# Gated layer: packing of the edge products into PSUM, the edge weight layout, and the home of the message accumulator

A Trainium2 kernel in raw Bass, reviewed for correctness before it was run.

## The reference

~~~python
import numpy as np
import jax
import jax.numpy as jnp
def _softmax(x, axis=-1):
    return jax.nn.softmax(x, axis=axis)
def _gelu(x):
    return jax.nn.gelu(x, approximate=True)
def _silu(x):
    return jax.nn.silu(x)
def _sigmoid(x):
    return jax.nn.sigmoid(x)
def _layernorm(x, axis=-1, eps=1e-05):
    m = jnp.mean(x, axis=axis, keepdims=True)
    v = jnp.var(x, axis=axis, keepdims=True)
    return (x - m) / jnp.sqrt(v + eps)
def _scatter_add(tgt, idx, src, axis=0):
    return tgt.at[idx].add(src)
def _segment_sum(src, seg, n):
    return jax.ops.segment_sum(src, seg, n)
kernel_name = 'mk_gnn_preln_d4_gnn_r32_91e867'
def setup_inputs(seed: int=0):
    np.random.seed(seed)
    _w = jnp.asarray
    def _rec_inputs():
        import jax
        import jax.numpy as jnp
        _gk = jax.random.key(seed)
        x = -0.0001006 + 1 * jax.random.normal(jax.random.fold_in(_gk, 1), (3125, 96), jnp.float32)
        src = jax.random.randint(jax.random.fold_in(_gk, 2), (100000,), 0, 3125, jnp.int32)
        dst = jnp.minimum((3125 * jax.random.uniform(jax.random.fold_in(_gk, 3), (100000,)) ** 2.0).astype(jnp.int32), 99999)
        _o = jnp.argsort(dst, stable=True)
        src = src[_o]
        dst = dst[_o]
        edge_attr_32 = 0.000196303 + 1.00016 * jax.random.normal(jax.random.fold_in(_gk, 11), (100000, 32), jnp.float32)
        edge_attr_96 = 5.93493e-05 + 1.00006 * jax.random.normal(jax.random.fold_in(_gk, 12), (100000, 96), jnp.float32)
        return (x, src, dst, edge_attr_32, edge_attr_96)
    x, src, dst, edge_attr_32, edge_attr_96 = _rec_inputs()
    def _L0_gnn_setup():
        import jax, jax.numpy as jnp
        import numpy as np
        K = 10
        ALPHA = 0.1
        BETA = 0.9
        N_NODES = 50000
        N_EDGES = 25000
        D_FEAT = 96
        key = jax.random.key(seed)
        k1, k2, k3 = jax.random.split(key, 3)
        x = jax.random.normal(k1, (N_NODES, D_FEAT), dtype=jnp.float32)
        row = jax.random.randint(k2, (N_EDGES,), 0, N_NODES, dtype=jnp.int64)
        col = jax.random.randint(k3, (N_EDGES,), 0, N_NODES, dtype=jnp.int64)
        edge_index = jnp.stack([row, col], axis=0)
        return {'x': x, 'edge_index': edge_index}
    _L0_gnn_all = _L0_gnn_setup()
    _L0_gnn_in = {k: v for k, v in _L0_gnn_all.items() if k in ()}
    del _L0_gnn_all
    def _L1_gnn_setup():
        import jax, jax.numpy as jnp
        import numpy as np
        N_NODES = 50000
        N_EDGES = 25000
        NUM_FEATURES = 96
        HIDDEN = 96
        def _glorot(key, fan_in, fan_out):
            s = np.sqrt(6.0 / (fan_in + fan_out)).astype(np.float32)
            return jax.random.uniform(key, (fan_in, fan_out), minval=-s, maxval=s, dtype=jnp.float32)
        def _gcn_conv(x, src, dst, W, b):
            n = x.shape[0]
            h = x @ W
            deg = jax.ops.segment_sum(jnp.ones_like(dst, dtype=h.dtype), dst, num_segments=n) + 1.0
            dinv = jax.lax.rsqrt(deg)
            norm = dinv[src] * dinv[dst]
            agg = jax.ops.segment_sum(h[src] * norm[:, None], dst, num_segments=n)
            return agg + h * (dinv * dinv)[:, None] + b
        key = jax.random.key(seed)
        ks = jax.random.split(key, 8)
        x = jax.random.normal(ks[0], (N_NODES, NUM_FEATURES), dtype=jnp.float32)
        edge_index = jax.random.randint(ks[1], (2, N_EDGES), 0, N_NODES, dtype=jnp.int64)
        return {'x': x, 'W1': _glorot(ks[2], NUM_FEATURES, HIDDEN), 'b1': jnp.zeros((HIDDEN,), jnp.float32), 'W2': _glorot(ks[3], HIDDEN, HIDDEN), 'b2': jnp.zeros((HIDDEN,), jnp.float32), 'W3': _glorot(ks[4], HIDDEN, HIDDEN), 'b3': jnp.zeros((HIDDEN,), jnp.float32), 'edge_index': edge_index}
    _L1_gnn_all = _L1_gnn_setup()
    _L1_gnn_in = {k: v for k, v in _L1_gnn_all.items() if k in ('W1', 'b1', 'W2', 'b2', 'W3', 'b3')}
    del _L1_gnn_all
    def _L2_gnn_setup():
        import jax, jax.numpy as jnp
        import numpy as np
        N_NODES = 50000
        N_EDGES = 25000
        DIM = 96
        key = jax.random.key(seed)
        k = jax.random.split(key, 6)
        x = jax.random.normal(k[0], (N_NODES, DIM), dtype=jnp.float32)
        edge_index = jax.random.randint(k[1], (2, N_EDGES), 0, N_NODES, dtype=jnp.int64)
        edge_attr = jax.random.normal(k[2], (N_EDGES, DIM), dtype=jnp.float32)
        scale = 1.0 / np.sqrt(DIM)
        W1 = jax.random.normal(k[3], (DIM, DIM), dtype=jnp.float32) * scale
        b1 = jnp.zeros((DIM,), dtype=jnp.float32)
        W2 = jax.random.normal(k[4], (DIM, DIM), dtype=jnp.float32) * scale
        b2 = jnp.zeros((DIM,), dtype=jnp.float32)
        return {'x': x, 'edge_index': edge_index, 'edge_attr': edge_attr, 'W1': W1, 'b1': b1, 'W2': W2, 'b2': b2}
    _L2_gnn_all = _L2_gnn_setup()
    _L2_gnn_in = {k: v for k, v in _L2_gnn_all.items() if k in ('W1', 'b1', 'W2', 'b2')}
    del _L2_gnn_all
    def _L3_gnn_setup():
        import jax, jax.numpy as jnp
        import numpy as np
        N, E = (50000, 25000)
        ND, ED = (96, 32)
        def _gelu(x):
            return jax.nn.gelu(x, approximate=False)
        key = jax.random.key(seed)
        ks = jax.random.split(key, 16)
        s = lambda fan_in: 1.0 / np.sqrt(fan_in)
        inp = {'x': jax.random.normal(ks[0], (N, ND), jnp.float32), 'edge_index': jax.random.randint(ks[1], (2, E), 0, N, jnp.int32), 'edge_attr': jax.random.normal(ks[2], (E, ED), jnp.float32), 'mW1': jax.random.uniform(ks[3], (ND + ED, ND), jnp.float32, -s(ND + ED), s(ND + ED)), 'mb1': jnp.zeros((ND,), jnp.float32), 'mW2': jax.random.uniform(ks[4], (ND, ND), jnp.float32, -s(ND), s(ND)), 'mb2': jnp.zeros((ND,), jnp.float32), 'gW1': jax.random.uniform(ks[5], (ND + ED, ND), jnp.float32, -s(ND + ED), s(ND + ED)), 'gb1': jnp.zeros((ND,), jnp.float32), 'gW2': jax.random.uniform(ks[6], (ND, 1), jnp.float32, -s(ND), s(ND)), 'gb2': jnp.zeros((1,), jnp.float32), 'uW1': jax.random.uniform(ks[7], (2 * ND, ND), jnp.float32, -s(2 * ND), s(2 * ND)), 'ub1': jnp.zeros((ND,), jnp.float32), 'uW2': jax.random.uniform(ks[8], (ND, ND), jnp.float32, -s(ND), s(ND)), 'ub2': jnp.zeros((ND,), jnp.float32), 'ln_g': jnp.ones((ND,), jnp.float32), 'ln_b': jnp.zeros((ND,), jnp.float32)}
        return inp
    _L3_gnn_all = _L3_gnn_setup()
    _L3_gnn_in = {k: v for k, v in _L3_gnn_all.items() if k in ('mW1', 'mb1', 'mW2', 'mb2', 'gW1', 'gb1', 'gW2', 'gb2', 'uW1', 'ub1', 'uW2', 'ub2', 'ln_g', 'ln_b')}
    del _L3_gnn_all
    return {'x': x, 'src': src, 'dst': dst, 'edge_attr_32': edge_attr_32, 'edge_attr_96': edge_attr_96, 'L1_gnn_W1': _L1_gnn_in['W1'], 'L1_gnn_b1': _L1_gnn_in['b1'], 'L1_gnn_W2': _L1_gnn_in['W2'], 'L1_gnn_b2': _L1_gnn_in['b2'], 'L1_gnn_W3': _L1_gnn_in['W3'], 'L1_gnn_b3': _L1_gnn_in['b3'], 'L2_gnn_W1': _L2_gnn_in['W1'], 'L2_gnn_b1': _L2_gnn_in['b1'], 'L2_gnn_W2': _L2_gnn_in['W2'], 'L2_gnn_b2': _L2_gnn_in['b2'], 'L3_gnn_mW1': _L3_gnn_in['mW1'], 'L3_gnn_mb1': _L3_gnn_in['mb1'], 'L3_gnn_mW2': _L3_gnn_in['mW2'], 'L3_gnn_mb2': _L3_gnn_in['mb2'], 'L3_gnn_gW1': _L3_gnn_in['gW1'], 'L3_gnn_gb1': _L3_gnn_in['gb1'], 'L3_gnn_gW2': _L3_gnn_in['gW2'], 'L3_gnn_gb2': _L3_gnn_in['gb2'], 'L3_gnn_uW1': _L3_gnn_in['uW1'], 'L3_gnn_ub1': _L3_gnn_in['ub1'], 'L3_gnn_uW2': _L3_gnn_in['uW2'], 'L3_gnn_ub2': _L3_gnn_in['ub2'], 'L3_gnn_ln_g': _L3_gnn_in['ln_g'], 'L3_gnn_ln_b': _L3_gnn_in['ln_b']}
def reference(x, src, dst, edge_attr_32, edge_attr_96, L1_gnn_W1, L1_gnn_b1, L1_gnn_W2, L1_gnn_b2, L1_gnn_W3, L1_gnn_b3, L2_gnn_W1, L2_gnn_b1, L2_gnn_W2, L2_gnn_b2, L3_gnn_mW1, L3_gnn_mb1, L3_gnn_mW2, L3_gnn_mb2, L3_gnn_gW1, L3_gnn_gb1, L3_gnn_gW2, L3_gnn_gb2, L3_gnn_uW1, L3_gnn_ub1, L3_gnn_uW2, L3_gnn_ub2, L3_gnn_ln_g, L3_gnn_ln_b):
    import jax
    import jax.numpy as jnp
    def _L0_gnn_ref(x, edge_index):
        import jax, jax.numpy as jnp
        import numpy as np
        K = 10
        ALPHA = 0.1
        BETA = 0.9
        N_NODES = 50000
        N_EDGES = 25000
        D_FEAT = 96
        n = x.shape[0]
        row, col = (edge_index[0], edge_index[1])
        ones = jnp.ones((edge_index.shape[1],), dtype=x.dtype)
        deg_row = jnp.maximum(jax.ops.segment_sum(ones, row, num_segments=n), 1.0)
        deg_col = jnp.maximum(jax.ops.segment_sum(ones, col, num_segments=n), 1.0)
        w = jax.lax.rsqrt(deg_row[row] * deg_col[col])
        def spmm(feat):
            msg = feat[col] * w[:, None]
            return jax.ops.segment_sum(msg, row, num_segments=n)
        h = x
        out = h
        for _ in range(K):
            out = spmm(out) * BETA + h * ALPHA
        theta = BETA ** K + ALPHA * sum((BETA ** i for i in range(K)))
        return out / jnp.asarray(theta, dtype=x.dtype)
    def _L1_gnn_ref(x, W1, b1, W2, b2, W3, b3, edge_index):
        import jax, jax.numpy as jnp
        import numpy as np
        N_NODES = 50000
        N_EDGES = 25000
        NUM_FEATURES = 96
        HIDDEN = 96
        def _glorot(key, fan_in, fan_out):
            s = np.sqrt(6.0 / (fan_in + fan_out)).astype(np.float32)
            return jax.random.uniform(key, (fan_in, fan_out), minval=-s, maxval=s, dtype=jnp.float32)
        def _gcn_conv(x, src, dst, W, b):
            n = x.shape[0]
            h = x @ W
            deg = jax.ops.segment_sum(jnp.ones_like(dst, dtype=h.dtype), dst, num_segments=n) + 1.0
            dinv = jax.lax.rsqrt(deg)
            norm = dinv[src] * dinv[dst]
            agg = jax.ops.segment_sum(h[src] * norm[:, None], dst, num_segments=n)
            return agg + h * (dinv * dinv)[:, None] + b
        src, dst = (edge_index[0], edge_index[1])
        h = jax.nn.relu(_gcn_conv(x, src, dst, W1, b1))
        h = jax.nn.relu(_gcn_conv(h, src, dst, W2, b2))
        return _gcn_conv(h, src, dst, W3, b3)
    def _L2_gnn_ref(x, edge_index, edge_attr, W1, b1, W2, b2):
        import jax, jax.numpy as jnp
        import numpy as np
        N_NODES = 50000
        N_EDGES = 25000
        DIM = 96
        src = edge_index[0]
        dst = edge_index[1]
        msg = jax.nn.relu(x[src] + edge_attr)
        aggr = jax.ops.segment_sum(msg, dst, num_segments=x.shape[0])
        h = x + aggr
        h = jax.nn.relu(h @ W1 + b1) @ W2 + b2
        return x + jax.nn.relu(h)
    def _L3_gnn_ref(x, edge_index, edge_attr, mW1, mb1, mW2, mb2, gW1, gb1, gW2, gb2, uW1, ub1, uW2, ub2, ln_g, ln_b):
        import jax, jax.numpy as jnp
        import numpy as np
        N, E = (50000, 25000)
        ND, ED = (96, 32)
        def _gelu(x):
            return jax.nn.gelu(x, approximate=False)
        src, dst = (edge_index[0], edge_index[1])
        edge_input = jnp.concatenate([x[src], edge_attr], axis=-1)
        messages = _gelu(edge_input @ mW1 + mb1) @ mW2 + mb2
        gates = jax.nn.sigmoid(_gelu(edge_input @ gW1 + gb1) @ gW2 + gb2)
        aggregated = jax.ops.segment_sum(messages * gates, dst, num_segments=x.shape[0])
        combined = jnp.concatenate([x, aggregated], axis=-1)
        update = _gelu(combined @ uW1 + ub1) @ uW2 + ub2
        h = x + update
        mu = jnp.mean(h, axis=-1, keepdims=True)
        var = jnp.mean(jnp.square(h - mu), axis=-1, keepdims=True)
        return (h - mu) * jax.lax.rsqrt(var + 1e-05) * ln_g + ln_b
    edge_index = jnp.stack([src, dst])
    h = jnp.maximum(_layernorm(x, axis=-1), 0.0)
    x = x + _L0_gnn_ref(h, edge_index)
    h = jnp.maximum(_layernorm(x, axis=-1), 0.0)
    x = x + _L1_gnn_ref(h, L1_gnn_W1, L1_gnn_b1, L1_gnn_W2, L1_gnn_b2, L1_gnn_W3, L1_gnn_b3, edge_index)
    h = jnp.maximum(_layernorm(x, axis=-1), 0.0)
    x = x + _L2_gnn_ref(h, edge_index, edge_attr_96, L2_gnn_W1, L2_gnn_b1, L2_gnn_W2, L2_gnn_b2)
    h = jnp.maximum(_layernorm(x, axis=-1), 0.0)
    x = x + _L3_gnn_ref(h, edge_index, edge_attr_32, L3_gnn_mW1, L3_gnn_mb1, L3_gnn_mW2, L3_gnn_mb2, L3_gnn_gW1, L3_gnn_gb1, L3_gnn_gW2, L3_gnn_gb2, L3_gnn_uW1, L3_gnn_ub1, L3_gnn_uW2, L3_gnn_ub2, L3_gnn_ln_g, L3_gnn_ln_b)
    return x
_drawn_inputs = setup_inputs
def setup_inputs(seed=0):
    import zlib
    import numpy as np
    out = dict(_drawn_inputs(seed))
    spreads = {'L1_gnn_b1': (0.0, 0.396),
     'L1_gnn_b2': (0.0, 0.1),
     'L1_gnn_b3': (0.0, 0.1),
     'L2_gnn_b1': (0.0, 2.0),
     'L2_gnn_b2': (0.0, 2.0),
     'L3_gnn_mb1': (0.0, 2.0),
     'L3_gnn_mb2': (0.0, 2.0),
     'L3_gnn_gb1': (0.0, 2.0),
     'L3_gnn_ub1': (0.0, 2.0),
     'L3_gnn_ub2': (0.0, 2.0),
     'L3_gnn_ln_g': (1.0, 0.6),
     'L3_gnn_ln_b': (0.0, 0.8)}
    factors = {'edge_attr_32': 8.0,
     'L3_gnn_mW1': 3.134,
     'L3_gnn_mW2': 2.917,
     'L3_gnn_gW1': 8.0,
     'L3_gnn_gW2': 22.192}
    for name, (base, spread) in spreads.items():
        noise = np.random.default_rng([zlib.crc32(name.encode()), seed]).standard_normal(out[name].shape)
        drawn = base * np.exp(spread * noise) if base else spread * noise
        out[name] = jnp.asarray(drawn.astype(out[name].dtype))
    for name, factor in factors.items():
        out[name] = (out[name] * factor).astype(out[name].dtype)
    return out
~~~

## The kernel before

This version failed with a data race:

~~~text
PsumBankConflict: PSUM bank conflict (core 0): PE WRITE(gate_sums) and the earlier DVE WRITE(gate_sums) both use PSUM bank 7, partitions 0-31, and nothing orders them: the earlier instruction is DVE instruction #2779 and engine PE is only synchronized with DVE instructions through #2778. Two engines may not access one 2048-byte PSUM bank within the same 32-partition quadrant at the same time, reads included and whether or not their bytes overlap (here partitions 0-96 on DVE and 0-127 on PE): the bank is one single-ported RAM per partition and the hardware does not arbitrate. On trn2 the NEFF runs to completion and NRT reports TRAINIUM_NC_ERROR_TYPE_PSUM_COLLISION (NRT_EXEC_COMPLETED_WITH_ERR, code 1004), a colliding read can return corrupted data and a colliding Activation or DVE write is mostly dropped; measured for every pairing of a PE write, an Activation read or write and a DVE read or write in one block, clean across quadrants and across banks. Order the two with a semaphore wait, or put them on different banks. (neuron-cc's scheduler fences such pairs, in a pass concourse does not run; Tile serializes the accesses to each PSUM bank.)
Prior Instruction I-22026 : DVE Memset out=[dt.float32@gate_sums_set+3968:[[4096, 97], [1, 64]]] mode=Const constant=0  update:S[gate_chain]++1
[cut]
~~~

Parts that the change does not touch are left out, as marked.

~~~python
import concourse.bass as bass
from concourse import mybir
from contextlib import ExitStack
N = 3125
D = 96
DE = 32
E = 100000
NP = 125
NT = N // NP
EP = 128
GT = 8
NG = 98
ET = NG * GT
SUB = 4
NPAIR = ET // 2
CW = N + 3
BANK = 512
HOPS = 10
ALPHA = 0.1
BETA = 0.9
THETA = BETA ** HOPS + ALPHA * sum(BETA ** i for i in range(HOPS))
LIFT = 64.0
EPS = 1e-5
LOADS = 25
FAR = 8192.0
SPAN = 64
RING = 7
CHUNK = 7
STEPS = 8191
WIN = 20
NW = -(-N // WIN)
WB = 4
ROUND = 12582912.0
WROW = 12
PAIRS = 65535
GROUPS = [(m, min(4, NT - m)) for m in range(0, NT, 4)]
# ... lines 37 to 40 left out
ALU = mybir.AluOpType
ACT = mybir.ActivationFunctionType
AX = mybir.AxisListType.X
# ... lines 44 to 55 left out
def inverse_root(nc, link, act_in, act_out, dve, value, root, inv, tmp, nth):
# ... lines 57 to 62 left out
    link(nc.vector.tensor_tensor(inv, inv, tmp, ALU.mult))
def normalize_relu(nc, link, act_in, act_out, dve, x, h, square, s, nth, relu=True):
    mean, var, root, inv, tmp = (s[:, i, :] for i in range(5))
    link(nc.vector.reduce_sum(mean, x, AX))
# ... lines 67 to 77 left out
class Memory:
    def __init__(self, nc, ctx, stage):
        self.nc, self.ctx, self.stage = nc, ctx, stage
    def sb(self, name, shape, dt):
        return self.ctx.enter_context(self.nc.sbuf_tensor(f"{self.stage}_{name}", shape, dt))
    def ps(self, name, shape, dt):
        return self.ctx.enter_context(self.nc.psum_tensor(f"{self.stage}_{name}", shape, dt))
    def sem(self, name):
        return self.ctx.enter_context(self.nc.semaphore(f"{self.stage}_{name}"))
def count_edges(nc, g, x, src, dst, dst_groups):
    with ExitStack() as ctx:
# ... lines 89 to 151 left out
        def _(pool):
            nc.gpsimd.iota(first, [[WIN, NW]], base=0, channel_multiplier=0,
                           allow_small_or_imprecise_dtypes=True).then_inc(made, 1)
            nc.gpsimd.iota(last, [[WIN, NW]], base=WIN - 1, channel_multiplier=0,
                           allow_small_or_imprecise_dtypes=True).then_inc(made, 1)
            nc.gpsimd.iota(pair_no, [[1, 4]], base=0, channel_multiplier=4,
                           allow_small_or_imprecise_dtypes=True).then_inc(made, 1)
            nc.gpsimd.memset(ident[:, :], 0.0).then_inc(placed, 1)
            nc.gpsimd.memset(before, 1.0).then_inc(placed, 1)
# ... lines 161 to 172 left out
            nc.gpsimd.iota(start_at[:, :], [[-WIN * NT, NW]], base=0, channel_multiplier=0,
                           allow_small_or_imprecise_dtypes=True).then_inc(made, 1)
            nc.gpsimd.iota(iota, [[1, WIN * NT]], base=0, channel_multiplier=0,
                           allow_small_or_imprecise_dtypes=True).then_inc(made, 1)
            nc.gpsimd.iota(pairs2, [[1, 128], [0, 2]], base=0, channel_multiplier=0,
                           allow_small_or_imprecise_dtypes=True).then_inc(made, 1)
        @block.scalar
        def _(act):
            def empty(w, b, wide, end):
                act.wait_ge(used, end + 2)
                to = g["counts"][0:NP, :].rearrange("p (h w) -> p h w", w=CW)[:, :, bass.ds(w * WIN, wide)]
                got = sums[0:NP, b, 0:WIN * NT].rearrange("p (t h) -> p h t", h=NT)[:, :, 0:wide]
                nc.scalar.activation(to, got, ACT.Copy).then_inc(emptied[b], 1)
            act.wait_ge(tables, 1)
            with act.Fori(0, NW // WB) as i:
# ... lines 188 to 197 left out
        def _(dve):
# ... lines 199 to 244 left out
            dve.sem_inc(spans, 1)
            dve.wait_ge(rows, 1)
            table = wins[:, :].rearrange("a (w k) -> a w k", k=WROW)
            whole, left = NW // WB, NW % WB
# ... lines 249 to 263 left out
            dve.wait_ge(tables, 1)
            def compare(w, begin, end, lo):
                with dve.Fori(begin, end) as s:
                    tile = within(nc, (s + lo - begin) * 2, ET - 2)
# ... lines 268 to 288 left out
        def _(pe):
# ... lines 290 to 294 left out
            for a, (w0, n) in enumerate(part_w):
                nc.tensor.transpose(wins_ps[0:n, 256 * a:256 * a + NG], lo_part[:, w0:w0 + n], ident[0:NG, 0:NG])
                end = nc.tensor.transpose(wins_ps[0:n, 256 * a + 128:256 * a + 128 + NG], hi_part[:, w0:w0 + n],
                                          ident[0:NG, 0:NG])
            end.then_inc(turned, 1)
            pe.wait_ge(spans, 1)
            def row(to, column, matrix, start=True, stop=True):
                return nc.tensor.matmul(to, column, matrix, start=start, stop=stop)
            far = part_w[1][1]
# ... lines 304 to 307 left out
            row(steps_ps[0:1, 0:NG + 1], strides, before[0:NG, 0:NG + 1])
            row(steps_ps[0:1, 128:128 + NG], lowest, ident[0:NG, 0:NG]).then_inc(rows, 1)
            pe.wait_ge(tables, 1)
            def gather(i, b, begin, end):
                pe.wait_ge(emptied[b], i + 1)
                nc.tensor.matmul(sums[:, b, 0:WIN * NT], zeros[:, 0:128], zeros[:, 0:WIN * NT],
# ... lines 314 to 332 left out
            for m0 in range(NT):
                for k in range(NT):
                    at = k * CW + m0 * NP
                    end = nc.tensor.matmul(table_ps[:, m0:m0 + 1], g["counts"][0:NP, at:at + 128], ones[:, :],
                                           start=(k == 0), stop=(k == NT - 1))
            end.then_inc(degrees, 1)
def power_iterations(nc, g):
    with ExitStack() as ctx:
# ... lines 341 to 357 left out
        def _(act):
            def square_root(nth):
                act.wait_ge(root_asked, nth)
                nc.scalar.activation(s[:, 2, :], s[:, 1, :], ACT.Sqrt).then_inc(root_done, 1)
            def highs(seen, to):
                for q, (m0, n) in enumerate(GROUPS):
                    act.wait_ge(value, seen + (q + 1))
# ... lines 365 to 374 left out
        def _(dve):
# ... lines 376 to 387 left out
            for q, (m0, n) in enumerate(GROUPS):
                dve.wait_ge(high, q + 1)
                nc.vector.tensor_tensor(half[0][:, m0:m0 + n, D:2 * D], t[:, m0:m0 + n, :],
                                        half[0][:, m0:m0 + n, 0:D], ALU.subtract).then_inc(split, 1)
            link(nc.vector.tensor_scalar(h[:, :, :], t[:, :, :], ALPHA, None, ALU.mult))
            dve.wait_ge(degrees, 1)
# ... lines 394 to 399 left out
            dve.wait_ge(drained, 2)
            def hop(done, to):
                for q, (m0, n) in enumerate(GROUPS):
                    g0 = 4 * ((q + to + 1) % 2)
# ... lines 404 to 412 left out
                    nc.vector.tensor_tensor(half[to][:, m0:m0 + n, D:2 * D], v, half[to][:, m0:m0 + n, 0:D],
                                            ALU.subtract).then_inc(split, 1)
            with dve.Fori(0, HOPS // 2) as i:
                hop(i * (2 * ngr), 1)
# ... lines 417 to 423 left out
        def _(pe):
# ... lines 425 to 429 left out
            last.then_inc(degrees, 1)
            def hop(done, frm):
                for q, (m0, n) in enumerate(GROUPS):
                    g0 = 4 * ((q + frm) % 2)
                    pe.wait_ge(drained, done + (q + 1))
                    for i in range(n):
                        for k in range(NT):
                            if q == 0 and i == 0 and k % 4 == 0:
                                pe.wait_ge(split, done + (k // 4 + 1))
                            at = k * CW + (m0 + i) * NP
                            last = nc.tensor.matmul(sums[:, g0 + i, 0:2 * D], counts[0:NP, at:at + 128],
# ... lines 441 to 445 left out
def transpose_counts(nc, g, stage):
    with ExitStack() as ctx:
# ... lines 448 to 469 left out
        def _(act):
            for c, (a, b, n) in enumerate(chunks):
                if a is not None:
                    act.wait_ge(full, c + 1)
                    got = far[0:NP, c % 4, 0:512].rearrange("p (n w) -> p n w", w=128)[:, 0:n, 0:NP]
                    to = counts[:, a, b * NP:(b + n) * NP].rearrange("p (n w) -> p n w", w=NP)
                    nc.scalar.activation(to, got, ACT.Copy).then_inc(far_out, 1)
        @block.tensor
        def _(pe):
# ... lines 479 to 496 left out
def convolutions(nc, g, weights, biases):
    with ExitStack() as ctx:
# ... lines 499 to 539 left out
        def _(dve):
# ... lines 541 to 545 left out
            for c in range(3):
                for q, (m0, n) in enumerate(GROUPS):
# ... lines 548 to 556 left out
                    nc.vector.tensor_tensor(parts[:, m0:m0 + n, 2 * D:3 * D], h[:, m0:m0 + n, :],
                                            parts[:, m0:m0 + n, D:2 * D], ALU.subtract).then_inc(split, 1)
                for q, (m0, n) in enumerate(GROUPS):
                    k = c * ngr + q
# ... lines 561 to 573 left out
        def _(pe):
            pe.wait_ge(loaded, 96)
            for c in range(3):
# ... lines 577 to 601 left out
                for q, (m0, n) in enumerate(GROUPS):
# ... lines 603 to 607 left out
                    for i in range(n):
                        for j in range(NT):
                            if q == 0 and i == 0 and j % 4 == 0:
                                pe.wait_ge(split, c * ngr + j // 4 + 1)
                            at = j * CW + (m0 + i) * NP
                            last = nc.tensor.matmul(sums[:, 4 * (q % 2) + i, 0:3 * D], counts[0:NP, at:at + 128],
# ... lines 614 to 620 left out
def message_layer(nc, g, src, dst, edges, w1, b1, w2, b2):
    with ExitStack() as ctx:
        m = Memory(nc, ctx, "msg")
        x, h, s = g["x"], g["h"], g["s"]
        table = nc.dram_tensor("h_rows", [N, D], F32, kind="Internal").ap()
# ... lines 626 to 644 left out
        edge_first = m.sem("edge_first")
        added = m.sem("added"); sent = m.sem("sent"); group_done = m.sem("group_done")
        onehot_ready = m.sem("onehot_ready"); step_summed = m.sem("step_summed"); step_added = m.sem("step_added")
        hidden = m.sem("hidden"); hidden_out = m.sem("hidden_out")
# ... lines 649 to 652 left out
        def _(sp):
# ... lines 654 to 659 left out
            sp.dma_start(b2_sb[:, :], b2.unsqueeze(0).to_broadcast([NP, D])).then_inc(loaded, 16)
            for chunk in range(NG // CHUNK):
                to = edge[:, chunk % 2, :, :, :].rearrange("p c k d -> p (c k d)")
                if chunk == 0:
                    sp.dma_start(to[:, 0:GT * D], edges[0, :, 0:GT * D]).then_inc(edge_first, 16)
                    sp.dma_start(to[:, GT * D:], edges[0, :, GT * D:]).then_inc(edge_ready[0], 16)
                    continue
                if chunk >= 2:
                    sp.wait_ge(added, RING + CHUNK * (chunk - 1))
                sp.dma_start(to, edges[chunk, :, :]).then_inc(edge_ready[chunk % 2], 16)
        @block.gpsimd
        def _(pool):
            nc.gpsimd.iota(iota[:, :], [[1, N + SPAN]], base=0, channel_multiplier=0,
                           allow_small_or_imprecise_dtypes=True).then_inc(made, 1)
            nc.gpsimd.memset(aggT[:, N:N + SPAN], 0.0).then_inc(made, 1)
            pool.wait_ge(loaded, 96)
            pool.wait_ge(stored, 16)
            for group in range(NG):
                r = group % RING
                pool.wait_ge(group_done, group + 1)
                for k in range(GT):
                    at = group * GT + k
                    nc.gpsimd.indirect_dma_start(
                        out=rows[:, r, k, :], out_offset=None, in_=table,
                        in_offset=bass.IndirectOffsetOnAxis(ap=src_i[:, at:at + 1], axis=0),
                    ).then_inc(rows_ready[r], 16)
        @block.scalar
        def _(act):
# ... lines 688 to 692 left out
            for group in range(NG):
                r = group % RING
                act.wait_ge(added, group + 1 + RING)
                nc.scalar.activation(rows[:, r, :, :], rows[:, r, :, :], ACT.Relu).then_inc(sent, 1)
            act.wait_ge(loaded, 96)
            for q, (m0, n) in enumerate(GROUPS):
# ... lines 699 to 706 left out
        def _(dve):
# ... lines 708 to 712 left out
            def add_edges(group):
                turn, r = divmod(group, RING)
                chunk, c = divmod(group, CHUNK)
                if group == 0:
                    dve.wait_ge(edge_first, 16)
                elif group == 1 or c == 0:
                    dve.wait_ge(edge_ready[chunk % 2], 16 * (chunk // 2 + 1))
                dve.wait_ge(rows_ready[r], 16 * GT * (turn + 1))
                nc.vector.tensor_tensor(rows[:, r, :, :], rows[:, r, :, :], edge[:, chunk % 2, c, :, :],
                                        ALU.add).then_inc(added, 1)
            def sum_messages(group):
                begin, end, base = group_steps(nc, g, mybir.EngineType.DVE, group)
                with dve.Fori(begin, end) as step:
                    at = within(nc, base + (step - begin) * SPAN, N)
                    nodes = iota[:, bass.ds(at, SPAN)].unsqueeze(1).to_broadcast([EP, GT, SPAN])
                    targets = dst_f[:, group * GT:(group + 1) * GT].unsqueeze(2).to_broadcast([EP, GT, SPAN])
                    nc.vector.tensor_tensor(onehot[:, :, :], nodes, targets, ALU.is_equal).then_inc(onehot_ready, 1)
                    to = aggT[:, bass.ds(at, SPAN)]
                    dve.wait_ge(step_added, step + 1)
                    dve.wait_ge(step_summed, step + 1)
                    nc.vector.tensor_tensor(to, to, sums[0:D, 0, 0:SPAN], ALU.add).then_inc(step_added, 1)
                dve.sem_inc(group_done, 1)
            for group in range(NG):
# ... lines 736 to 749 left out
        def _(pe):
            pe.sem_inc(added, RING)
            pe.sem_inc(group_done, RING)
            pe.sem_inc(step_added, 1)
# ... lines 754 to 760 left out
            for group in range(NG):
                begin, end, _ = group_steps(nc, g, mybir.EngineType.PE, group)
                pe.wait_ge(sent, group + 1)
                with pe.Fori(begin, end) as step:
                    pe.wait_ge(step_added, step + 1)
                    pe.wait_ge(onehot_ready, step + 1)
                    for k in range(GT):
                        last = nc.tensor.matmul(sums[0:D, 0, 0:SPAN], rows[:, group % RING, k, :], onehot[:, k, :],
                                                start=(k == 0), stop=(k == GT - 1))
                    last.then_inc(step_summed, 1)
            pe.wait_ge(group_done, NG + RING)
            for q, (m0, n) in enumerate(GROUPS):
                if q >= 2:
                    pe.wait_ge(hidden_out, q - 1)
                nc.tensor.matmul(sums[0:D, 2 + q % 2, 0:n * NP], w1_sb[:, :], aggT[:, m0 * NP:(m0 + n) * NP],
                                 start=True, stop=True).then_inc(hidden, 1)
                pe.wait_ge(hidden_out, q + 1)
                if q >= 2:
                    pe.wait_ge(mixed_out, q - 1)
                for i in range(n):
                    last = nc.tensor.matmul(sums[0:NP, 4 + q % 2, i * 128:i * 128 + D],
                                            hid[:, q % 2, i * NP:(i + 1) * NP], w2_sb[:, :], start=True, stop=True)
                last.then_inc(mixed, 1)
def gated_layer(nc, g, src, dst, edges_T, mw1, mb1, mw2, mb2, gw1, gb1, gw2, gb2, uw1, ub1, uw2, ub2, ln_g, ln_b, out):
    with ExitStack() as ctx:
        m = Memory(nc, ctx, "gate")
        x, h, s = g["x"], g["h"], g["s"]
        src_i = m.sb("src_i", [EP, ET], I32)
        dst_i = m.sb("dst_i", [EP, ET], I32)
        dst_f = m.sb("dst_f", [EP, ET], F32)
        iota = m.sb("iota", [EP, N + SPAN], F32)
        rows = m.sb("rows", [EP, RING, GT, 2 * D], F32)
        onehot = m.sb("onehot", [EP, GT, SPAN], F32)
        table = nc.dram_tensor("first_rows", [N, 2 * D], F32, kind="Internal").ap()
        edge = m.sb("edge", [4 * DE, 2, CHUNK, 2, EP], F32)
        passed = m.sb("passed", [EP, 4, GT, D + 1], F32)
        gated = m.sb("gated", [EP, 2, GT, D], F32)
        gate = m.sb("gate", [EP, 3, GT], F32)
        aggT = m.sb("aggT", [D + 1, N + SPAN], F32)
        first = m.sb("first", [NP, 2, 4, 2 * D], F32)
        hT = m.sb("hT", [D, N], F32)
        wh = m.sb("wh", [D, 2 * D], F32)
        we = m.sb("we", [4 * DE, 2 * 2 * D], F32)
        b1_sb = m.sb("b1", [NP, 2 * D], F32)
        gw2_sb = m.sb("gw2", [EP, D], F32)
        gb2_sb = m.sb("gb2", [EP, 1], F32)
        mw2_sb = m.sb("mw2", [D + 1, D], F32)
        uh = m.sb("uh", [D, D], F32)
        ua = m.sb("ua", [D, D], F32)
        ub1_sb = m.sb("ub1", [D, 1], F32)
        uw2_sb = m.sb("uw2", [D, D], F32)
        ub2_sb = m.sb("ub2", [NP, D], F32)
        scale_sb = m.sb("scale", [NP, D], F32)
        shift_sb = m.sb("shift", [NP, D], F32)
        mT = m.sb("mT", [D, 4 * NP], F32)
        hid = m.sb("hid", [D, 4 * NP], F32)
        t = m.sb("t", [NP, NT, D], F32)
        sums = m.ps("sums", [128, 8, BANK], F32)
        total = sums[0:D + 1, 7, 4 * D:4 * D + SPAN]
        stored = m.sem("stored"); loaded = m.sem("loaded"); made = m.sem("made"); chain = m.sem("chain")
        hT_ready = m.sem("hT_ready"); hT_out = m.sem("hT_out")
        first_ready = m.sem("first_ready"); first_out = m.sem("first_out")
        first_stored = [m.sem(f"first_stored{i}") for i in range(2)]
        rows_ready = [m.sem(f"rows_ready{r}") for r in range(RING)]
        edge_ready = [m.sem(f"edge_ready{r}") for r in range(2)]
        cleared = m.sem("cleared")
        edge_mixed = m.sem("edge_mixed"); added = m.sem("added"); rows_used = m.sem("rows_used")
        gate_in = m.sem("gate_in"); weighed = m.sem("weighed"); gate_sum = m.sem("gate_sum")
        gate_out = m.sem("gate_out"); group_done = m.sem("group_done")
        onehot_made = m.sem("onehot_made"); onehot_ready = m.sem("onehot_ready")
        step_summed = m.sem("step_summed"); step_added = m.sem("step_added"); all_summed = m.sem("all_summed")
        second = m.sem("second"); hidden = m.sem("hidden"); mixed = m.sem("mixed")
        second_out = m.sem("second_out")
        hidden_out = m.sem("hidden_out"); mixed_out = m.sem("mixed_out")
        root_asked = m.sem("root_asked"); root_done = m.sem("root_done"); written = m.sem("written")
        block = ctx.enter_context(nc.Block())
        @block.sync
        def _(sp):
            row = lambda v, n: v.unsqueeze(0).to_broadcast([n, v.shape[0]])
            loads = [(src_i[:, :], src), (dst_i[:, :], dst),
                     (wh[:, 0:D], mw1[0:D, :]), (wh[:, D:2 * D], gw1[0:D, :]),
                     (b1_sb[:, 0:D], row(mb1, NP)), (b1_sb[:, D:2 * D], row(gb1, NP)),
                     (gw2_sb[:, :], row(gw2.rearrange("d a -> (d a)"), EP)), (gb2_sb[:, :], row(gb2, EP)),
                     (mw2_sb[0:D, :], mw2), (mw2_sb[D:D + 1, :], row(mb2, 1)),
                     (uh[:, :], uw1[0:D, :]), (ua[:, :], uw1[D:2 * D, :]), (ub1_sb[:, :], ub1.unsqueeze(1)),
                     (uw2_sb[:, :], uw2), (ub2_sb[:, :], row(ub2, NP)),
                     (scale_sb[:, :], row(ln_g, NP)), (shift_sb[:, :], row(ln_b, NP))]
            for to, frm in loads:
                sp.dma_start(to, frm).then_inc(loaded, 16)
            assert len(loads) + 8 == LOADS
            sp.wait_ge(cleared, 1)
            for k in range(4):
                at = 2 * D * (k % 2)
                sp.dma_start(we[DE * k:DE * (k + 1), at:at + D], mw1[D:D + DE, :]).then_inc(loaded, 16)
                sp.dma_start(we[DE * k:DE * (k + 1), at + D:at + 2 * D], gw1[D:D + DE, :]).then_inc(loaded, 16)
            def load_edges(chunk):
                to = edge[:, chunk % 2, :, :, :].rearrange("p c h e -> p (c h e)")
                sp.dma_start(to, edges_T[chunk, :, :]).then_inc(edge_ready[chunk % 2], 16)
            for chunk in range(2):
                load_edges(chunk)
            tiles = table.rearrange("(t p) d -> p t d", p=NP)
            for q, (m0, n) in enumerate(GROUPS):
                sp.wait_ge(first_out, q + 1)
                sp.dma_start(tiles[:, m0:m0 + n, :], first[:, q % 2, 0:n, :]).then_inc(first_stored[q % 2], 16)
            for chunk in range(2, NG // CHUNK):
                sp.wait_ge(edge_mixed, CHUNK * (chunk - 1))
                load_edges(chunk)
            sp.wait_ge(written, 1)
            sp.dma_start(out.rearrange("(t p) d -> p t d", p=NP), x[:, :, :]).then_inc(stored, 16)
            sp.wait_ge(stored, 16)
        @block.gpsimd
        def _(pool):
            nc.gpsimd.memset(we[:, :], 0.0).then_inc(cleared, 1)
            nc.gpsimd.iota(iota[:, :], [[1, N + SPAN]], base=0, channel_multiplier=0,
                           allow_small_or_imprecise_dtypes=True).then_inc(made, 1)
            nc.gpsimd.memset(aggT[:, :], 0.0).then_inc(made, 1)
            nc.gpsimd.memset(passed[:, :, :, D:D + 1], 1.0).then_inc(made, 1)
            pool.wait_ge(loaded, 16 * LOADS)
            for i in range(2):
                pool.wait_ge(first_stored[i], 16 * ((len(GROUPS) + 1 - i) // 2))
            for group in range(NG):
                r = group % RING
                if group >= RING:
                    pool.wait_ge(rows_used, group - RING + 1)
                for k in range(GT):
                    at = group * GT + k
                    nc.gpsimd.indirect_dma_start(
                        out=rows[:, r, k, :], out_offset=None, in_=table,
                        in_offset=bass.IndirectOffsetOnAxis(ap=src_i[:, at:at + 1], axis=0),
                    ).then_inc(rows_ready[r], 16)
        @block.scalar
        def _(act):
# ... lines 893 to 897 left out
            def activate(group):
                r = rows[:, group % RING, :, :]
                act.wait_ge(added, group + 1)
                if group >= 2:
                    act.wait_ge(gate_sum, group - 1)
# ... lines 903 to 909 left out
                                     bias=gb2_sb[:, 0:1]).then_inc(gate_out, 1)
            for turn in range(NG + 1):
                if turn < NG:
                    activate(turn)
                if turn:
                    open_gates(turn - 1)
            for q, (m0, n) in enumerate(GROUPS):
                act.wait_ge(second, q + 1)
                nc.scalar.activation(mT[:, 0:n * NP], sums[0:D, 1, 0:n * NP], ACT.Copy).then_inc(second_out, 1)
                act.wait_ge(hidden, q + 1)
                nc.scalar.activation(hid[:, 0:n * NP], sums[0:D, 2, 0:n * NP], ACT.Gelu,
                                     bias=ub1_sb[:, 0:1]).then_inc(hidden_out, 1)
            act.wait_ge(root_asked, 1)
            nc.scalar.activation(s[:, 2, :], s[:, 1, :], ACT.Sqrt).then_inc(root_done, 1)
        @block.vector
        def _(dve):
            link = Chain(dve, chain)
            dve.wait_ge(loaded, 16 * LOADS)
            dve.wait_ge(made, 3)
            link(nc.vector.tensor_scalar(gb2_sb[:, :], gb2_sb[:, :], 0.5, None, ALU.mult))
            link(nc.vector.tensor_copy(dst_f[:, :], dst_i[:, :]))
            for q, (m0, n) in enumerate(GROUPS):
                dve.wait_ge(first_ready, q + 1)
                if q >= 2:
                    dve.wait_ge(first_stored[q % 2], 16 * (q // 2))
                got = sums[0:NP, 2 + 2 * (q % 2):4 + 2 * (q % 2), :].rearrange("p b (a d) -> p (b a) d", d=256)
                nc.vector.tensor_tensor(first[:, q % 2, 0:n, :], got[:, 0:n, 0:2 * D],
                                        b1_sb[:, :].unsqueeze(1).to_broadcast([NP, n, 2 * D]),
                                        ALU.add).then_inc(first_out, 1)
            def add_edges(group):
                turn, r = divmod(group, RING)
                dve.wait_ge(rows_ready[r], 16 * GT * (turn + 1))
                dve.wait_ge(edge_mixed, group + 1)
                to = rows[:, r, :, :].rearrange("p (b a) d -> p b (a d)", a=2)
                b = 4 * (group % 2)
                nc.vector.tensor_tensor(to, to, sums[:, b:b + 4, 0:2 * 2 * D], ALU.add).then_inc(added, 1)
            def sum_gates(group):
                values = gated[:, group % 2, :, :]
                dve.wait_ge(gate_in, group + 1)
                nc.vector.tensor_tensor(values, values, gw2_sb[:, :].unsqueeze(1).to_broadcast([EP, GT, D]),
                                        ALU.mult).then_inc(weighed, 1)
                dve.wait_ge(weighed, group + 1)
                nc.vector.reduce_sum(gate[:, group % 3, :], values, AX).then_inc(gate_sum, 1)
            def add_step(at, step):
                dve.wait_ge(step_summed, step + 1)
                dve.wait_ge(step_added, step + 1)
                to = aggT[:, bass.ds(within(nc, at, N), SPAN)]
                nc.vector.scalar_tensor_tensor(out=to, in0=total, scalar=0.5, in1=to,
                                               op0=ALU.mult, op1=ALU.add).then_inc(step_added, 1)
            def sum_messages(group):
                dve.wait_ge(gate_out, group + 1)
                begin, end, base = group_steps(nc, g, mybir.EngineType.DVE, group)
                with dve.Fori(begin, end) as step:
                    add_step(dve.snap(stretch), step)
                    at = within(nc, base + (step - begin) * SPAN, N)
                    dve.reg_mov(stretch, at)
                    nodes = iota[:, bass.ds(at, SPAN)].unsqueeze(1).to_broadcast([EP, GT, SPAN])
                    targets = dst_f[:, group * GT:(group + 1) * GT].unsqueeze(2).to_broadcast([EP, GT, SPAN])
                    open_by = gate[:, group % 3, :].unsqueeze(2).to_broadcast([EP, GT, SPAN])
                    nc.vector.tensor_tensor(onehot[:, :, :], nodes, targets, ALU.is_equal).then_inc(onehot_made, 1)
                    dve.wait_ge(onehot_made, step + 1)
                    nc.vector.scalar_tensor_tensor(out=onehot[:, :, :], in0=open_by, scalar=1.0, in1=onehot[:, :, :],
                                                   op0=ALU.add, op1=ALU.mult).then_inc(onehot_ready, 1)
                dve.sem_inc(group_done, 1)
                return end
            stretch = dve.alloc_register("stretch")
            dve.reg_mov(stretch, N)
            link(nc.vector.memset(total, 0.0))
            for turn in range(NG + 2):
                if turn < NG:
# ... lines 980 to 987 left out
            for q, (m0, n) in enumerate(GROUPS):
# ... lines 989 to 994 left out
                link(nc.vector.tensor_tensor(v, v, h[:, m0:m0 + n, :], ALU.add))
            square = rows[0:NP, 0:2, :, :].rearrange("p r k d -> p (r k d)")[:, 0:NT * D].rearrange(
                "p (t d) -> p t d", d=D)
            normalize_relu(nc, link, root_asked, root_done, dve, t[:, :, :], h[:, :, :], square, s, 1, relu=False)
            wide = [NP, NT, D]
            link(nc.vector.tensor_tensor(h[:, :, :], h[:, :, :], scale_sb[:, :].unsqueeze(1).to_broadcast(wide), ALU.mult))
            link(nc.vector.tensor_tensor(h[:, :, :], h[:, :, :], shift_sb[:, :].unsqueeze(1).to_broadcast(wide), ALU.add))
            nc.vector.tensor_tensor(x[:, :, :], x[:, :, :], h[:, :, :], ALU.add).then_inc(written, 1)
        @block.tensor
        def _(pe):
            pe.sem_inc(step_summed, 1)
            pe.sem_inc(step_added, 1)
            pe.wait_ge(loaded, 16 * LOADS)
            def first_rows(q):
                m0, n = GROUPS[q]
                pe.wait_ge(hT_out, q + 1)
                if q >= 2:
                    pe.wait_ge(first_out, q - 1)
                for i in range(n):
                    last = nc.tensor.matmul(sums[0:NP, 2 + 2 * (q % 2) + i // 2, 256 * (i % 2):256 * (i % 2) + 2 * D],
                                            hT[:, (m0 + i) * NP:(m0 + i + 1) * NP], wh[:, :], start=True, stop=True)
                last.then_inc(first_ready, 1)
            for q, (m0, n) in enumerate(GROUPS):
                if q >= 2:
                    pe.wait_ge(hT_out, q - 1)
                for i in range(n):
                    last = nc.tensor.transpose(sums[0:D, q % 2, i * 128:i * 128 + NP], h[:, m0 + i, :],
                                               g["ident"][0:NP, 0:NP])
                last.then_inc(hT_ready, 1)
                if q:
                    first_rows(q - 1)
            first_rows(len(GROUPS) - 1)
            pe.wait_ge(first_out, len(GROUPS))
            def mix_edges(group):
                chunk, c = divmod(group, CHUNK)
                if c == 0:
                    pe.wait_ge(edge_ready[chunk % 2], 16 * (chunk // 2 + 1))
                if group >= 2:
                    pe.wait_ge(added, group - 1)
                for pair in range(GT // 2):
                    half, k0 = pair // 2, 2 * DE * (pair % 2)
                    last = nc.tensor.matmul(sums[:, 4 * (group % 2) + pair, 0:2 * 2 * D],
                                            edge[k0:k0 + 2 * DE, chunk % 2, c, half, :], we[k0:k0 + 2 * DE, :],
                                            start=True, stop=True)
                last.then_inc(edge_mixed, 1)
            def sum_messages(group):
                begin, end, _ = group_steps(nc, g, mybir.EngineType.PE, group)
                pe.wait_ge(rows_used, group + 1)
                with pe.Fori(begin, end) as step:
                    pe.wait_ge(step_added, step + 2)
                    pe.wait_ge(onehot_ready, step + 1)
                    for k in range(GT):
                        last = nc.tensor.matmul(total, passed[:, group % 4, k, :], onehot[:, k, :],
                                                start=(k == 0), stop=(k == GT - 1))
                    last.then_inc(step_summed, 1)
            mix_edges(0)
            for turn in range(NG + 2):
                if turn + 1 < NG:
                    mix_edges(turn + 1)
                if turn > 1:
                    sum_messages(turn - 2)
            pe.wait_ge(all_summed, 1)
            for q, (m0, n) in enumerate(GROUPS):
                if q:
                    pe.wait_ge(second_out, q)
                nc.tensor.matmul(sums[0:D, 1, 0:n * NP], mw2_sb[:, :], aggT[:, m0 * NP:(m0 + n) * NP],
                                 start=True, stop=True).then_inc(second, 1)
                pe.wait_ge(second_out, q + 1)
                nc.tensor.matmul(sums[0:D, 2, 0:n * NP], uh[:, :], hT[:, m0 * NP:(m0 + n) * NP],
                                 start=True, stop=False)
                nc.tensor.matmul(sums[0:D, 2, 0:n * NP], ua[:, :], mT[:, 0:n * NP],
                                 start=False, stop=True).then_inc(hidden, 1)
                pe.wait_ge(hidden_out, q + 1)
                if q:
                    pe.wait_ge(mixed_out, q)
                for i in range(n):
                    last = nc.tensor.matmul(sums[0:NP, 3, i * 128:i * 128 + D], hid[:, i * NP:(i + 1) * NP],
                                            uw2_sb[:, :], start=True, stop=True)
                last.then_inc(mixed, 1)
def build(nc, x, src, dst, dst_groups, weights, biases, edges_96, edges_32, l2, l3, out, probe=None):
    with ExitStack() as ctx:
# ... lines 1076 to 1082 left out
        with ExitStack() as dense:
# ... lines 1084 to 1090 left out
            with nc.sbuf_tensor("dense_t", [NP, NT, D], F32) as t:
# ... lines 1092 to 1105 left out
def kernel(**inputs):
# ... lines 1107 to 1113 left out
    arrays = {
# ... lines 1115 to 1118 left out
        "edges_96": np.ascontiguousarray(padded(inputs["edge_attr_96"], 0).reshape(NG // CHUNK, CHUNK * GT, EP, D)
                                         .transpose(0, 2, 1, 3)).reshape(NG // CHUNK, EP, CHUNK * GT * D),
        "edges_32": np.ascontiguousarray(padded(inputs["edge_attr_32"], 0).reshape(NG // CHUNK, CHUNK, 2, 4, EP, DE)
                                         .transpose(0, 3, 5, 1, 2, 4)).reshape(NG // CHUNK, 4 * DE, CHUNK * 2 * EP),
    }
    for name in _L1 + _L2 + _L3:
        arrays[name] = np.asarray(inputs[name])
    nc = bacc.Bacc("TRN2", target_bir_lowering=False, num_devices=1)
    t = {name: nc.dram_tensor(name, a.shape, mybir.dt.from_np(a.dtype), kind="ExternalInput").ap()
         for name, a in arrays.items()}
    out = nc.dram_tensor("out", (N, D), F32, kind="ExternalOutput").ap()
# ... lines 1130 to 1134 left out
~~~

## The change

The gated layer multiplies each group's edge features by their weights on TensorE, and VectorE adds the products to the gathered rows. The change widens `we` to a four-block diagonal of 768 columns, so one matmul operand covers four edge tiles and a group's 1536 product columns fill exactly three PSUM banks. Even groups use banks 0 to 2 and odd groups banks 3 to 5. That leaves bank 6 for `total`, so the accumulator's `memset` and its later reads share a bank with no edge product.

~~~diff
--- before.py
+++ after.py
@@ -799,9 +799,9 @@
         aggT = m.sb("aggT", [D + 1, N + SPAN], F32)
         first = m.sb("first", [NP, 2, 4, 2 * D], F32)
         hT = m.sb("hT", [D, N], F32)
         wh = m.sb("wh", [D, 2 * D], F32)
-        we = m.sb("we", [4 * DE, 2 * 2 * D], F32)
+        we = m.sb("we", [4 * DE, 4 * 2 * D], F32)
         b1_sb = m.sb("b1", [NP, 2 * D], F32)
         gw2_sb = m.sb("gw2", [EP, D], F32)
         gb2_sb = m.sb("gb2", [EP, 1], F32)
         mw2_sb = m.sb("mw2", [D + 1, D], F32)
@@ -815,9 +815,9 @@
         mT = m.sb("mT", [D, 4 * NP], F32)
         hid = m.sb("hid", [D, 4 * NP], F32)
         t = m.sb("t", [NP, NT, D], F32)
         sums = m.ps("sums", [128, 8, BANK], F32)
-        total = sums[0:D + 1, 7, 4 * D:4 * D + SPAN]
+        total = sums[0:D + 1, 6, 0:SPAN]
         stored = m.sem("stored"); loaded = m.sem("loaded"); made = m.sem("made"); chain = m.sem("chain")
         hT_ready = m.sem("hT_ready"); hT_out = m.sem("hT_out")
         first_ready = m.sem("first_ready"); first_out = m.sem("first_out")
         first_stored = [m.sem(f"first_stored{i}") for i in range(2)]
@@ -849,9 +849,9 @@
                 sp.dma_start(to, frm).then_inc(loaded, 16)
             assert len(loads) + 8 == LOADS
             sp.wait_ge(cleared, 1)
             for k in range(4):
-                at = 2 * D * (k % 2)
+                at = 2 * D * k
                 sp.dma_start(we[DE * k:DE * (k + 1), at:at + D], mw1[D:D + DE, :]).then_inc(loaded, 16)
                 sp.dma_start(we[DE * k:DE * (k + 1), at + D:at + 2 * D], gw1[D:D + DE, :]).then_inc(loaded, 16)
             def load_edges(chunk):
                 to = edge[:, chunk % 2, :, :, :].rearrange("p c h e -> p (c h e)")
@@ -939,11 +939,12 @@
             def add_edges(group):
                 turn, r = divmod(group, RING)
                 dve.wait_ge(rows_ready[r], 16 * GT * (turn + 1))
                 dve.wait_ge(edge_mixed, group + 1)
-                to = rows[:, r, :, :].rearrange("p (b a) d -> p b (a d)", a=2)
-                b = 4 * (group % 2)
-                nc.vector.tensor_tensor(to, to, sums[:, b:b + 4, 0:2 * 2 * D], ALU.add).then_inc(added, 1)
+                to = rows[:, r, :, :].rearrange("p k d -> p (k d)")
+                b = 3 * (group % 2)
+                products = sums[:, b:b + 3, :].rearrange("p b w -> p (b w)")
+                nc.vector.tensor_tensor(to, to, products, ALU.add).then_inc(added, 1)
             def sum_gates(group):
                 values = gated[:, group % 2, :, :]
                 dve.wait_ge(gate_in, group + 1)
                 nc.vector.tensor_tensor(values, values, gw2_sb[:, :].unsqueeze(1).to_broadcast([EP, GT, D]),
@@ -1030,13 +1031,13 @@
                 if c == 0:
                     pe.wait_ge(edge_ready[chunk % 2], 16 * (chunk // 2 + 1))
                 if group >= 2:
                     pe.wait_ge(added, group - 1)
-                for pair in range(GT // 2):
-                    half, k0 = pair // 2, 2 * DE * (pair % 2)
-                    last = nc.tensor.matmul(sums[:, 4 * (group % 2) + pair, 0:2 * 2 * D],
-                                            edge[k0:k0 + 2 * DE, chunk % 2, c, half, :], we[k0:k0 + 2 * DE, :],
-                                            start=True, stop=True)
+                b, wide, split = 3 * (group % 2), 4 * 2 * D, BANK // 2
+                for half, bank, to, frm, end in ((0, b, 0, 0, BANK), (0, b + 1, 0, BANK, wide),
+                                                 (1, b + 1, split, 0, split), (1, b + 2, 0, split, wide)):
+                    last = nc.tensor.matmul(sums[:, bank, to:to + end - frm], edge[:, chunk % 2, c, half, :],
+                                            we[:, frm:end], start=True, stop=True)
                 last.then_inc(edge_mixed, 1)
             def sum_messages(group):
                 begin, end, _ = group_steps(nc, g, mybir.EngineType.PE, group)
                 pe.wait_ge(rows_used, group + 1)
~~~

## The check

The check is the build for the chip, then a run in the instruction-level simulator with its race detector on. The run must end, and the outputs must be finite and agree with the reference within bounds. The ways it can end:

A. it passes
B. a data race: two accesses to the same memory (SBUF, PSUM or DRAM) that nothing orders, a PSUM bank conflict among them
C. a semaphore race: a wait that different increments can meet, or an increment or clear that is not ordered with a wait and can change what the wait sees
D. deadlock or hang: instructions wait on each other for ever, whether the build finds the cycle, the simulator stops, or the run times out
E. NaN or inf turns up in an output or on the way
F. wrong values: finite, but they differ from the reference by more than the check allows
G. a read of memory that was never written or still holds another tile's data, or an access out of bounds
H. the build refuses the kernel: no space, an operand or instruction that the hardware rules do not allow, or a check of the builder such as low-precision accumulation
I. the chip stops the program with an error

## The review, before the run

**Bank ownership, the highest risk.** `b = 3 * (group % 2)` gives banks 0-2 or 3-5 in both `mix_edges` and `add_edges`. `total = sums[0:D + 1, 6, 0:SPAN]` is alone in bank 6. The earlier transposes use banks 0 and 1, `first_rows` uses 2 to 5, and the closing phase uses 1, 2 and 3. The conflict of the earlier version, the memset against `mix_edges(1)`, is therefore gone by address.

**Memset against the first accumulation.** PE's first write to bank 6 waits for `step_added` to reach `step + 2`, which is 2. PE's own `sem_inc` supplies one; the other can come only from DVE's `add_step` for step 0. That runs after the linked memset and reads its zeros into the spare columns at N. Ordered.

**Bank 6 in steady state.** DVE's `add_step(step)` waits for `step_summed >= step + 1`, which is the initial one plus `step` finished sums. PE overwrites only after `step_added >= step + 2`. Reads and writes alternate strictly. `onehot` has one buffer, and the same wait covers it.

**Product banks.** `mix_edges(group)` waits for `added >= group - 1`, so `add_edges(group - 2)`, the last reader of those three banks, has finished. `add_edges` waits for `edge_mixed >= group + 1`, raised by the last of four in-order matmuls. For groups 0 and 1, `pe.wait_ge(first_out, len(GROUPS))` covers banks 2 to 5. The `hT_out` waits in `first_rows` cover banks 0 and 1. After the loop, `all_summed` comes behind every `add_edges`.

**Column arithmetic.** A group has 8 × 192 = 1536 columns, which is 3 × 512.
- Half 0: `we[0:512]` fills bank b; `we[512:768]` goes to b+1 columns 0:256.
- Half 1: `we[0:256]` goes to b+1 columns 256:512; `we[256:768]` fills b+2.
- Flattened, half 0 covers 0:768 and half 1 covers 768:1536, which matches `rows` seen as `p (k d)`.
- No matmul exceeds 512 columns or crosses a bank.

**Two start matmuls in bank b+1.** The second clears the written bits of the first's columns, but not their data (the Trainium skill, PSUM — Partial Sum Buffer). Both groups are single matmuls with `stop=True`, so nothing accumulates later. `first_rows` already packs a bank this way.

**Weights.** Block k sits on partitions 32k:32k+32 and columns 192k:192k+192, from `at = 2 * D * k`. Pool clears all of `we`, and SP waits on `cleared` before the eight loads. The off-diagonal blocks are finite zeros. The load count is 17 + 8 = 25, equal to `LOADS`. The `edges_32` transpose puts (tile in half, feature) on partitions, so a K=128 contraction picks the right block. Every partition of `edge` is loaded.

**The DVE operand.** `products` is one contiguous run over three banks. The old operand also spanned banks, so a multi-bank read is not new. Only one input comes from PSUM.

**Space.** `we` grows by 1536 bytes per partition. The tensors listed for this stage total about 153 KB, and `x` and `h` add about 19 KB. This fits.

**Numerics.** The products are the same, with added zero terms.

**Deadlock.** PE mixes `turn + 1` before it sums `turn - 2`. Its wait on `added` needs DVE's previous turn only. No cycle.

**`passed`, four deep.** `activate(g)` waits for `added >= g + 1`. DVE's `add_edges(g)` follows the first `add_step` of group g-3, which waited for the last sum of group g-4. Slot reuse is ordered, provided each group has at least one step.

**Least trusted place.** The pipelined `add_step`, with its `stretch` register and the hidden turn schedule around `all_summed`, deserves the least trust. The earlier run stopped before it executed there. Its visible waits balance: `stretch` is snapped before it is overwritten, and the spare window at N is in bounds. The changed lines themselves close cleanly.

Chances: A 82%, B 6%, C 2%, D 2%, E 1%, F 4%, G 1%, H 2%, I 0%.

Forecast: A.

## The result

The version passed the check. It also gave the right result on a Trainium2 chip.

## Why

The version passed the check and also gave the right result on a Trainium2 chip. The explanation has to show why bank 6 is free of foreign traffic and why the new packing still yields the same numbers.

**The bank conflict.** The message of the earlier run puts the memset at offset 3968, which is 7 × 512 + 384: bank 7, column 384, 97 partitions. The PE write covers partitions 0-127. `total` has only 97 rows, so this write fits `mix_edges`, whose odd groups used banks 4 to 7 through `4 * (group % 2) + pair`. For the first two groups that function waits on no `added` value, so nothing tied it to the memset. The columns were disjoint, 0:384 against 384:448, but the bank was shared.

**Why the move needed the packing.** With four banks per group, two groups in flight took all eight. Putting `total` in bank 6 alone would still have met group 1's third pair. A group has 8 × 192 = 1536 columns, exactly three banks, so `b = 3 * (group % 2)` takes banks 0 to 5 and leaves 6 and 7 free. `total = sums[0:D + 1, 6, 0:SPAN]` now shares its bank with no edge product.

**Order within bank 6.** PE starts `step_added` and `step_summed` at 1. Its first sum waits for `pe.wait_ge(step_added, step + 2)`, which is 2, so it follows DVE's `add_step` for step 0, and that follows the memset. From then on DVE waits for `step_summed` at `step + 1` and PE for `step_added` at `step + 2`, so the two take turns. Had PE waited for `step + 1`, its own increment would have met the first wait, and the order after the memset would have rested on PE's other waits, such as `onehot_ready`, which DVE raises after the memset and after `add_step`.

**Reuse of the product banks.** `pe.wait_ge(added, group - 1)` means group 2 waits for one `added`, the reading of group 0. DVE's `dve.wait_ge(edge_mixed, group + 1)` covers all four matmuls, because only the last one increments and they run in order. Moving the increment to an earlier matmul would let DVE read a bank that is still being written.

**The numbers.** Half 0 fills flat columns 0:768 and half 1 fills 768:1536, in the order of `rows` read as `p (k d)`. Weight block k lies on partitions 32k to 32k+31 and columns 192k to 192k+191 by `at = 2 * D * k`. Keeping the old `k % 2` would have put blocks 0 and 2 in the same columns, and the 128-row contraction would have added two tiles together. The zeros outside the blocks come from Pool's memset of `we`, ordered before the loads by `cleared`.

**The shared bank.** Bank b+1 receives two matmuls with `start=True`. The Trainium skill page "PSUM — Partial Sum Buffer" says the second clears written bits and leaves the data alone. Each is a complete product, so no partial sum is lost. Splitting either product over two accumulating matmuls, interleaved with the other's start, would lose a partial sum.

**Not settled.** No run separates the new packing from the moved `total`. That the move alone would have failed is counted from the code, not run. DVE's turn schedule, the last `add_step` and the raising of `all_summed` lie in lines left out; the pass shows only that they hold together. Nothing shown times the change.

## On a chip

A simulator pass leaves open whether real engine timing meets an overlap in PSUM that was not modelled, since the Trainium skill page "PSUM — Partial Sum Buffer" says the hardware does not arbitrate bank collisions and a collision can drop writes or corrupt reads. For this version the reported right result on a Trainium2 chip speaks to that, though the number of chip runs is not shown.

## The review in hindsight

The forecast was right. The deciding step was the bank count: "banks 0-2 or 3-5 in both `mix_edges` and `add_edges`" and `total` "alone in bank 6". It was followed by the wait arithmetic for the memset, where PE's first wait of 2 can be met only after DVE's first `add_step`. The column arithmetic and the block positions in `we` closed the wrong-values path.

One step was stated more firmly than the printed code allows. "DVE's `add_edges(g)` follows the first `add_step` of group g-3" depends on the order inside DVE's turn loop, which is left out. It agrees with PE's visible `sum_messages(turn - 2)`, but it was an inference and should have been marked as one. The review did name that schedule as the place of least trust, and the pass bears the inference out without proving that particular order.

## What to carry to other kernels

When an accumulator shares a PSUM bank with other work in disjoint columns, check the bank and the 32-partition quadrants rather than the bytes, and look at the first trips, where reuse waits are often skipped. Before moving it, count the banks that every group in flight holds; a free bank may exist only after the other data is packed tighter. After a repacking, follow the flat column order from the writer through the bank boundaries to the reader, and check that each weight block has its own columns.
